# Layernorm, cumulative linear attention, and a capacity-limited top-2 FFN gate

A Trainium2 kernel in Tile, and a series of changes to it. Each change is traced through the code, then its result is given.

The kernel normalises 4096 token rows in eight blocks of 512, transposes them on the PE, and splits each operand of `products` into two float32r parts so that three matmuls form one fp32-accurate product. The first loop computes keys, values and the running sum of their products for each block, stores that sum to the DRAM tile `kvs`, copies `x` to `out` and collects router logits in `lg`. `routing` then ranks tokens per expert and scatters a permutation to `lst`, with selected tokens first and each token's weight beside its id. The second loop takes the first 2048 slots in four blocks, gathers their `x` and `kvs` rows, runs the FFN, query and output projections, and scatters the sums back to `out`. Tile pools rotate the buffers, and Tile generates waits from the recorded reads and writes of each tile.

## The reference

~~~python
import numpy as np
import jax
import jax.numpy as jnp
def _softmax(x, axis=-1):
    return jax.nn.softmax(x, axis=axis)
def _gelu(x):
    return jax.nn.gelu(x, approximate=True)
def _silu(x):
    return jax.nn.silu(x)
def _sigmoid(x):
    return jax.nn.sigmoid(x)
def _layernorm(x, axis=-1, eps=1e-05):
    m = jnp.mean(x, axis=axis, keepdims=True)
    v = jnp.var(x, axis=axis, keepdims=True)
    return (x - m) / jnp.sqrt(v + eps)
def _scatter_add(tgt, idx, src, axis=0):
    return tgt.at[idx].add(src)
def _segment_sum(src, seg, n):
    return jax.ops.segment_sum(src, seg, n)
kernel_name = 'mk_recurrent_d1_jaxref_r2_9564ea'
def setup_inputs(seed: int=0):
    np.random.seed(seed)
    _w = jnp.asarray
    def _L0_attn_setup():
        import jax, jax.numpy as jnp
        import numpy as np
        D_MODEL = 1024
        N_HEADS = 16
        HEAD_DIM = D_MODEL // N_HEADS
        SCALE = HEAD_DIM ** (-0.5)
        key = jax.random.key(seed)
        ks = jax.random.split(key, 9)
        B, L, D = (4, 2048, D_MODEL)
        s = 1.0 / np.sqrt(D)
        inp = {'x': jax.random.normal(ks[0], (B, L, D), dtype=jnp.float32)}
        inp['Wq'] = jax.random.normal(ks[1], (D, D), dtype=jnp.float32) * s
        inp['bq'] = jnp.zeros((D,), dtype=jnp.float32)
        inp['Wk'] = jax.random.normal(ks[2], (D, D), dtype=jnp.float32) * s
        inp['bk'] = jnp.zeros((D,), dtype=jnp.float32)
        inp['Wv'] = jax.random.normal(ks[3], (D, D), dtype=jnp.float32) * s
        inp['bv'] = jnp.zeros((D,), dtype=jnp.float32)
        inp['Wo'] = jax.random.normal(ks[4], (D, D), dtype=jnp.float32) * s
        inp['bo'] = jnp.zeros((D,), dtype=jnp.float32)
        return inp
    _L0_attn_in = _L0_attn_setup()
    def _L0_ffn_setup():
        import jax, jax.numpy as jnp
        import numpy as np
        E = 8
        K = 2
        CAP = 256
        H = 1024
        F = 4096
        key = jax.random.key(seed)
        ks = jax.random.split(key, 6)
        inp = {'hidden_states': jax.random.normal(ks[0], (2, 512, H), jnp.float32), 'router_w': jax.random.normal(ks[1], (E, H), jnp.float32) * (0.01 / np.sqrt(H)), 'w1': jax.random.normal(ks[2], (F, H), jnp.float32) * (1.0 / np.sqrt(H)), 'b1': jax.random.normal(ks[3], (F,), jnp.float32) * 0.01, 'w2': jax.random.normal(ks[4], (H, F), jnp.float32) * (1.0 / np.sqrt(F)), 'b2': jax.random.normal(ks[5], (H,), jnp.float32) * 0.01}
        return inp
    _L0_ffn_in = _L0_ffn_setup()
    _d = {'L0_attn_x': _L0_attn_in['x'], 'L0_attn_Wq': _L0_attn_in['Wq'], 'L0_attn_bq': _L0_attn_in['bq'], 'L0_attn_Wk': _L0_attn_in['Wk'], 'L0_attn_bk': _L0_attn_in['bk'], 'L0_attn_Wv': _L0_attn_in['Wv'], 'L0_attn_bv': _L0_attn_in['bv'], 'L0_attn_Wo': _L0_attn_in['Wo'], 'L0_attn_bo': _L0_attn_in['bo'], 'L0_ffn_router_w': _L0_ffn_in['router_w'], 'L0_ffn_w1': _L0_ffn_in['w1'], 'L0_ffn_b1': _L0_ffn_in['b1'], 'L0_ffn_w2': _L0_ffn_in['w2'], 'L0_ffn_b2': _L0_ffn_in['b2']}
    _x0 = _d['L0_attn_x']
    _d['L0_attn_x'] = jax.random.normal(jax.random.fold_in(jax.random.key(seed), 1), (4, 1024, 1024), dtype=_x0.dtype)
    del _x0
    return _d
def reference(L0_attn_x, L0_attn_Wq, L0_attn_bq, L0_attn_Wk, L0_attn_bk, L0_attn_Wv, L0_attn_bv, L0_attn_Wo, L0_attn_bo, L0_ffn_router_w, L0_ffn_w1, L0_ffn_b1, L0_ffn_w2, L0_ffn_b2):
    def _L0_attn_ref(x, Wq, bq, Wk, bk, Wv, bv, Wo, bo):
        import jax, jax.numpy as jnp
        import numpy as np
        D_MODEL = 1024
        N_HEADS = 16
        HEAD_DIM = D_MODEL // N_HEADS
        SCALE = HEAD_DIM ** (-0.5)
        B, L, D = x.shape
        H, Hd = (N_HEADS, HEAD_DIM)
        q = jnp.einsum('bld,ed->ble', x, Wq) + bq
        k = jnp.einsum('bld,ed->ble', x, Wk) + bk
        v = jnp.einsum('bld,ed->ble', x, Wv) + bv
        phi_q = jax.nn.elu(q) + 1.0
        phi_k = jax.nn.elu(k) + 1.0
        phi_q = phi_q.reshape(B, L, H, Hd)
        phi_k = phi_k.reshape(B, L, H, Hd)
        v = v.reshape(B, L, H, Hd)
        kv_sum = jnp.cumsum(phi_k * v, axis=1)
        context = (phi_q * kv_sum).reshape(B, L, D) * SCALE
        return jnp.einsum('bld,ed->ble', context, Wo) + bo
    def _L0_ffn_ref(hidden_states, router_w, w1, b1, w2, b2):
        import jax, jax.numpy as jnp
        import numpy as np
        E = 8
        K = 2
        CAP = 256
        H = 1024
        F = 4096
        orig_shape = hidden_states.shape
        x = hidden_states.reshape(-1, H)
        N = x.shape[0]
        logits = x @ router_w.T
        probs = jax.nn.softmax(logits, axis=-1)
        top_p, top_i = jax.lax.top_k(probs, K)
        expert_flat = top_i.T.reshape(-1)
        probs_flat = top_p.T.reshape(-1)
        token_idx = jnp.tile(jnp.arange(N), K)
        onehot = (expert_flat[:, None] == jnp.arange(E)[None, :]).astype(jnp.int32)
        pos = jnp.take_along_axis(jnp.cumsum(onehot, axis=0), expert_flat[:, None], axis=1)[:, 0] - 1
        keep = pos < CAP
        dest = expert_flat * CAP + pos
        dest_m = jnp.where(keep, dest, E * CAP)
        buf = jnp.zeros((E * CAP, H), x.dtype).at[dest_m].set(x[token_idx], mode='drop')
        h = jax.nn.gelu(buf @ w1.T + b1, approximate=False) @ w2.T + b2
        gathered = jnp.where(keep[:, None], h[jnp.where(keep, dest, 0)], 0.0) * probs_flat[:, None]
        out = jnp.zeros_like(x).at[token_idx].add(gathered)
        return out.reshape(orig_shape)
    x = L0_attn_x
    xn = _layernorm(x, axis=-1)
    s = _L0_attn_ref(xn, L0_attn_Wq, L0_attn_bq, L0_attn_Wk, L0_attn_bk, L0_attn_Wv, L0_attn_bv, L0_attn_Wo, L0_attn_bo)
    g = _silu(_L0_ffn_ref(xn, L0_ffn_router_w, L0_ffn_w1, L0_ffn_b1, L0_ffn_w2, L0_ffn_b2))
    x = x + s * g
    return x
_drawn_inputs = setup_inputs
def setup_inputs(seed=0):
    import zlib
    import numpy as np
    out = dict(_drawn_inputs(seed))
    spreads = {'L0_attn_bq': (0.0, 0.432),
     'L0_attn_bk': (0.0, 0.333),
     'L0_attn_bv': (0.0, 0.1),
     'L0_attn_bo': (0.0, 2.0)}
    factors = {'L0_ffn_b1': 8.0, 'L0_ffn_b2': 8.0}
    for name, (base, spread) in spreads.items():
        noise = np.random.default_rng([zlib.crc32(name.encode()), seed]).standard_normal(out[name].shape)
        drawn = base * np.exp(spread * noise) if base else spread * noise
        out[name] = jnp.asarray(drawn.astype(out[name].dtype))
    for name, factor in factors.items():
        out[name] = (out[name] * factor).astype(out[name].dtype)
    return out
~~~

## The kernel

This version passes the check below.

~~~python
from contextlib import ExitStack
import concourse.bass as bass
import concourse.tile as tile
from concourse import bass_isa, mybir
from concourse._compat import with_exitstack
from concourse.masks import make_identity, make_upper_triangular
F32 = mybir.dt.float32
F32R = mybir.dt.float32r
BF16 = mybir.dt.bfloat16
I32 = mybir.dt.int32
AF = mybir.ActivationFunctionType
ALU = mybir.AluOpType
AX = mybir.AxisListType
PSUM = bass.MemoryType.PSUM
DRAM = bass.MemoryType.DRAM
P = 128
NT = 4096
D = 1024
NF = 4096
NE = 8
CAP = 256
NSEL = NE * CAP
L = 1024
BT = 512
NJ = BT // P
DC = D // P
NQ = 4
NC = NT // P
EPS = 1e-5
@with_exitstack
def kernel_body(
    ctx: ExitStack,
    tc: tile.TileContext,
    x: bass.AP,
    wq: bass.AP,
    wk: bass.AP,
    wv: bass.AP,
    wo: bass.AP,
    w1: bass.AP,
    w2: bass.AP,
    rw: bass.AP,
    bias: bass.AP,
    out: bass.AP,
):
    nc = tc.nc
    cp = ctx.enter_context(tc.tile_pool(name="const", bufs=1))
    big = ctx.enter_context(tc.tile_pool(name="big", bufs=1))
    wp = ctx.enter_context(tc.tile_pool(name="wp", bufs=3))
    tp = ctx.enter_context(tc.tile_pool(name="tp", bufs=2))
    dp = ctx.enter_context(tc.tile_pool(name="dp", bufs=1, space=DRAM))
    mmp = ctx.enter_context(tc.tile_pool(name="mmp", bufs=4, space=PSUM))
    trp = ctx.enter_context(tc.tile_pool(name="trp", bufs=2, space=PSUM))
    kvs = dp.tile([NT, D], F32, name="kvs")
    lst = dp.tile([NT, 2], I32, name="lst")
    ident = cp.tile([P, P], F32, name="ident")
    make_identity(nc, ident)
    tri = cp.tile([P, P], BF16, name="tri")
    make_upper_triangular(nc, tri, val=1.0, diag=True)
    ones_b = cp.tile([P, P], BF16, name="ones_b")
    nc.gpsimd.memset(ones_b, 1.0)
    ones = cp.tile([P, BT], F32, name="ones")
    nc.gpsimd.memset(ones, 1.0)
    mhalf = cp.tile([P, NJ], F32, name="mhalf")
    nc.gpsimd.memset(mhalf, -0.5)
    ssum = cp.tile([2 * NE, NE], F32, name="ssum")
    nc.gpsimd.tensor_tensor(
        ssum, ident[: 2 * NE, 0:NE], ident[: 2 * NE, NE : 2 * NE], ALU.add
    )
    bs = cp.tile([P, 5 * DC + NF // P], F32, name="bs")
    nc.scalar.dma_start(bs, bias)
    bq, bk, bv, bo, b2 = (bs[:, i * DC : (i + 1) * DC] for i in range(5))
    b1 = bs[:, 5 * DC :]
    rw_raw = cp.tile([P, DC, NE], F32, name="rw_raw")
    nc.scalar.dma_start(rw_raw, rw)
    rws = cp.tile([P, DC, P], F32R, name="rws")
    nc.gpsimd.memset(rws.bitcast(F32), 0.0)
    nc.scalar.copy(rws[:, :, 0:NE], rw_raw)
    nc.vector.tensor_tensor(
        rws[:, :, NE : 2 * NE], rw_raw, rws[:, :, 0:NE].bitcast(F32), ALU.subtract
    )
    lg = cp.tile([P, NE, NC], F32, name="lg")
    carry = cp.tile([P, DC], F32, name="carry")
    lastf = cp.tile([P, 1], F32, name="lastf")
    lasti = cp.tile([P, 1], I32, name="lasti")
    def piece(src, n):
        wr = wp.tile([P, DC, P], F32, tag="wr", name=f"wr_{n}")
        nc.sync.dma_start(wr, src)
        ws = wp.tile([P, 2, DC, P], F32R, tag="ws", name=f"ws_{n}")
        nc.scalar.copy(ws[:, 0], wr)
        nc.vector.tensor_tensor(ws[:, 1], wr, ws[:, 0].bitcast(F32), ALU.subtract)
        return ws
    def products(ps, ws, mv, first, last, c0=0, c1=BT):
        for k in range(DC):
            nc.tensor.matmul(
                ps, ws[:, 0, k], mv[:, 0, k, c0:c1], start=first and k == 0, stop=False
            )
            nc.tensor.matmul(ps, ws[:, 0, k], mv[:, 1, k, c0:c1], start=False, stop=False)
            nc.tensor.matmul(
                ps, ws[:, 1, k], mv[:, 0, k, c0:c1], start=False, stop=last and k == DC - 1
            )
    def split(dst, src):
        nc.scalar.copy(dst[0], src)
        nc.vector.tensor_tensor(dst[1], src, dst[0].bitcast(F32), ALU.subtract)
    def norm_rows(xin, n):
        st = tp.tile([P, 2, 6], F32, tag="st", name=f"st_{n}")
        for h in range(2):
            nc.vector.bn_stats(st[:, h], xin[:, h * 512 : (h + 1) * 512])
        mv = tp.tile([P, 2], F32, tag="mv", name=f"mv_{n}")
        nc.vector.bn_aggr(mv, st)
        ve = tp.tile([P, 1], F32, tag="ve", name=f"ve_{n}")
        nc.vector.tensor_scalar(ve, mv[:, 1:2], EPS, None, ALU.add)
        r = tp.tile([P, 1], F32, tag="r", name=f"r_{n}")
        nc.gpsimd.tensor_tensor(r, ve, mhalf[:, 0:1], ALU.pow)
        t = tp.tile([P, 1], F32, tag="nt", name=f"nt_{n}")
        nc.vector.scalar_tensor_tensor(t, r, r, ve, ALU.mult, ALU.mult)
        nc.vector.tensor_scalar(t, t, -0.5, 1.5, ALU.mult, ALU.add)
        nc.vector.tensor_tensor(r, r, t, ALU.mult)
        xn = tp.tile([P, D], F32, tag="xn", name=f"xn_{n}")
        nc.vector.tensor_scalar(xn, xin, mv[:, 0:1], r, ALU.subtract, ALU.mult)
        return xn
    def transposed(src, n):
        pt = trp.tile([P, DC, P], F32, tag="tr", name=f"pt_{n}")
        for k in range(DC):
            nc.tensor.transpose(pt[:, k], src[:, k * P : (k + 1) * P], ident)
        return pt
    def prep(xt, xin, j, n):
        pt = transposed(norm_rows(xin, n), n)
        cols = slice(j * P, (j + 1) * P)
        split((xt[:, 0, :, cols], xt[:, 1, :, cols]), pt)
    def load_rows(b, j):
        xin = tp.tile([P, D], F32, tag="xin", bufs=3, name=f"xin_{b}_{j}")
        r0 = b * BT + j * P
        nc.sync.dma_start(xin, x[r0 : r0 + P, :])
        nc.scalar.dma_start(out[r0 : r0 + P, :], xin)
        return xin
    def router(xt, b):
        pl = mmp.tile([P, BT], F32, tag="mm", name=f"pl_{b}")
        for k in range(DC):
            for h in range(2):
                nc.tensor.matmul(
                    pl, rws[:, k], xt[:, h, k], start=k == 0 and h == 0, stop=k == DC - 1 and h == 1
                )
        lt = tp.tile([2 * NE, BT], F32, tag="t512", bufs=5, name=f"lt_{b}")
        nc.scalar.copy(lt, pl[: 2 * NE])
        pr = mmp.tile([P, NJ, NE], F32, tag="mm", name=f"pr_{b}")
        for j in range(NJ):
            nc.tensor.matmul(pr[:, j], lt[:, j * P : (j + 1) * P], ssum, start=True, stop=True)
        nc.vector.tensor_copy(
            lg[:, :, b * NJ : (b + 1) * NJ], pr.rearrange("p j e -> p e j")
        )
    def prep_tasks(xt, b, route=True):
        def one(j):
            prep(xt, load_rows(b, j), j, f"{b}_{j}")
        tasks = [lambda j=j: one(j) for j in range(NJ)]
        if route:
            tasks.append(lambda: router(xt, b))
        return tasks
    def elu1(ps, bcol, n, w):
        kb = tp.tile([P, BT], F32, tag="t512", bufs=5, name=f"kb_{n}")[:, :w]
        nc.scalar.activation(kb, ps, AF.Identity, bias=bcol)
        ex = tp.tile([P, BT], F32, tag="t512", bufs=5, name=f"ex_{n}")[:, :w]
        nc.vector.tensor_scalar(ex, kb, 0.0, None, ALU.min)
        nc.scalar.activation(ex, ex, AF.Exp)
        nc.vector.scalar_tensor_tensor(kb, kb, 1.0, ex, ALU.add, ALU.max)
        return kb
    def kv_chunk(xt, b, e, c0, c1, wks, wvs):
        n = f"{b}_{e}_{c0}"
        w = c1 - c0
        pk = mmp.tile([P, BT], F32, tag="mm", name=f"pk_{n}")[:, :w]
        products(pk, wks, xt, True, True, c0, c1)
        ph = elu1(pk, bk[:, e : e + 1], n, w)
        pv = mmp.tile([P, BT], F32, tag="mm", name=f"pv_{n}")[:, :w]
        products(pv, wvs, xt, True, True, c0, c1)
        nc.vector.scalar_tensor_tensor(ph, pv, bv[:, e : e + 1], ph, ALU.add, ALU.mult)
        ks = tp.tile([P, BT], F32, tag="t512", bufs=5, name=f"ks_{n}")[:, :w]
        fresh = (b * BT + c0) % L == 0
        nc.vector.tensor_tensor_scan(
            ks, ones[:, :w], ph, 0.0 if fresh else carry[:, e : e + 1], ALU.mult, ALU.add
        )
        nc.gpsimd.tensor_copy(carry[:, e : e + 1], ks[:, w - 1 : w])
        nj = w // P
        pt = trp.tile([P, DC, P], F32, tag="tr", name=f"pks_{n}")[:, :nj]
        for j in range(nj):
            nc.tensor.transpose(pt[:, j], ks[:, j * P : (j + 1) * P], ident)
        sg = tp.tile([P, NJ, P], F32, tag="t512", bufs=5, name=f"sg_{n}")[:, :nj]
        nc.scalar.copy(sg, pt)
        r0 = b * BT + c0
        nc.scalar.dma_start(
            kvs[r0 : r0 + w, e * P : (e + 1) * P].rearrange("(j p) e -> p j e", p=P), sg
        )
    def kv_block(xt, b, c0, c1, tasks):
        tasks = list(tasks)
        for e in range(DC):
            wks = piece(wk[e], f"k{b}_{c0}_{e}")
            wvs = piece(wv[e], f"v{b}_{c0}_{e}")
            kv_chunk(xt, b, e, c0, c1, wks, wvs)
            for _ in range(2):
                if tasks:
                    tasks.pop(0)()
        for t in tasks:
            t()
    def routing(rp):
        def t3(name, dt=F32):
            return rp.tile([P, NE, NC], dt, name=name)
        def over_e(a):
            return a.rearrange("p e c -> p c e")
        def wide(a):
            return a.unsqueeze(1).to_broadcast([P, NE, NC])
        rank = t3("rank")
        nc.gpsimd.iota(
            rank, pattern=[[-1, NE], [0, NC]], base=NE, channel_multiplier=0,
            allow_small_or_imprecise_dtypes=True,
        )
        tid_i = rp.tile([P, NC], I32, name="tid_i")
        nc.gpsimd.iota(tid_i, pattern=[[P, NC]], base=0, channel_multiplier=1)
        tid = rp.tile([P, NC], F32, name="tid")
        nc.gpsimd.tensor_copy(tid, tid_i)
        keep_on = rp.tile([P, NE, 2 * NC], F32, name="keep_on")
        nc.gpsimd.memset(keep_on, 1.0)
        nc.gpsimd.memset(keep_on[:, :, 0:1], 0.0)
        oh = rp.tile([P, NE, 2, NC], BF16, name="oh")
        m1 = rp.tile([P, NC], F32, name="m1")
        mx = rp.tile([P, NC], F32, name="mx")
        key = t3("key")
        lg2 = t3("lg2")
        for k in range(2):
            src = lg if k == 0 else lg2
            top = m1 if k == 0 else mx
            nc.vector.tensor_reduce(top, over_e(src), AX.X, ALU.max)
            nc.vector.tensor_tensor(key, src, wide(top), ALU.is_equal)
            nc.vector.tensor_tensor(key, key, rank, ALU.mult)
            km = rp.tile([P, NC], F32, name=f"km{k}")
            nc.vector.tensor_reduce(km, over_e(key), AX.X, ALU.max)
            nc.vector.tensor_tensor(oh[:, :, k], key, wide(km), ALU.is_equal)
            if k == 0:
                nc.vector.scalar_tensor_tensor(
                    lg2, oh[:, :, 0], -3.0e38, lg, ALU.mult, ALU.add
                )
        ex = t3("exl")
        nc.vector.tensor_tensor(ex, lg, wide(m1), ALU.subtract)
        nc.scalar.activation(ex, ex, AF.Exp)
        z = rp.tile([P, NC], F32, name="z")
        nc.vector.tensor_reduce(z, over_e(ex), AX.X, ALU.add)
        nc.vector.reciprocal(z, z)
        ohf = oh.rearrange("p e k c -> p (e k c)")
        pp = mmp.tile([P, 512], F32, tag="mm", name="pp")
        nc.tensor.matmul(pp, tri, ohf, start=True, stop=True)
        pa = mmp.tile([P, 512], F32, tag="mm", name="pa")
        nc.tensor.matmul(pa, ones_b, ohf, start=True, stop=True)
        inc = rp.tile([P, 512], F32, name="inc")
        nc.vector.tensor_tensor_scan(
            inc, keep_on.rearrange("p e c -> p (e c)"), pa, 0.0, ALU.mult, ALU.add
        )
        nc.vector.tensor_tensor(inc, inc, pa, ALU.subtract)
        nc.vector.tensor_tensor(inc, inc, pp, ALU.add)
        nc.vector.scalar_tensor_tensor(inc, inc, float(CAP), ohf, ALU.is_le, ALU.mult)
        kept = inc.rearrange("p (e k c) -> p e k c", e=NE, k=2)
        sel = rp.tile([P, NC], F32, name="sel")
        nc.vector.tensor_reduce(sel, kept.rearrange("p e k c -> p c e k"), AX.XY, ALU.max)
        kw = rp.tile([P, NE, 2, NC], F32, name="kw")
        for k in range(2):
            nc.vector.tensor_tensor(kw[:, :, k], kept[:, :, k], ex, ALU.mult)
        cw = rp.tile([P, NC], F32, name="cw")
        nc.vector.tensor_reduce(cw, kw.rearrange("p e k c -> p c e k"), AX.XY, ALU.add)
        row = rp.tile([P, NC, 2], I32, name="row")
        nc.vector.tensor_tensor(row.bitcast(F32)[:, :, 1], cw, z, ALU.mult)
        nc.vector.tensor_copy(row[:, :, 0], tid_i)
        selb = rp.tile([P, NC], BF16, name="selb")
        nc.vector.tensor_copy(selb, sel)
        p2 = mmp.tile([P, 2, NC], F32, tag="mm", name="p2")
        nc.tensor.matmul(p2[:, 0], tri, selb, start=True, stop=True)
        nc.tensor.matmul(p2[:, 1], ones_b, selb, start=True, stop=True)
        it = rp.tile([P, NC], F32, name="it")
        nc.vector.tensor_tensor_scan(it, ones[:, :NC], p2[:, 1], 0.0, ALU.mult, ALU.add)
        at = rp.tile([P, NC], F32, name="at")
        nc.vector.tensor_tensor(at, it, p2[:, 1], ALU.subtract)
        nc.vector.tensor_tensor(at, at, p2[:, 0], ALU.add)
        un = rp.tile([P, NC], F32, name="un")
        nc.vector.tensor_tensor(un, tid, at, ALU.subtract)
        nc.vector.tensor_scalar(un, un, it[:, NC - 1 : NC], None, ALU.add)
        nc.vector.scalar_tensor_tensor(at, at, -1.0, un, ALU.add, ALU.subtract)
        nc.vector.tensor_tensor(at, at, sel, ALU.mult)
        nc.vector.tensor_tensor(at, at, un, ALU.add)
        slot = rp.tile([P, NC], I32, name="slot")
        nc.vector.tensor_copy(slot, at)
        nc.vector.tensor_tensor(tid, tid, sel, ALU.mult)
        lm = rp.tile([P, 1], F32, name="lm")
        nc.vector.tensor_reduce(lm, tid, AX.X, ALU.max)
        nc.gpsimd.partition_all_reduce(lastf, lm, P, bass_isa.ReduceOp.max)
        nc.vector.tensor_copy(lasti, lastf)
        for c in range(NC):
            nc.gpsimd.indirect_dma_start(
                out=lst,
                out_offset=bass.IndirectOffsetOnAxis(ap=slot[:, c : c + 1], axis=0),
                in_=row[:, c],
                in_offset=None,
            )
    def new_xt(n):
        return big.tile([P, 2, DC, BT], F32R, tag="xt", bufs=2, name=f"xt_{n}")
    def new_hc(n):
        return big.tile([P, 2, DC, BT], F32R, tag="hc", bufs=1, name=f"hc_{n}")
    with tc.tile_pool(name="rp", bufs=1) as rp:
        xt = new_xt("0")
        for t in prep_tasks(xt, 0):
            t()
        for b in range(8):
            tasks = []
            nxt = None
            if b < 7:
                nxt = new_xt(f"{b + 1}")
                tasks += prep_tasks(nxt, b + 1)
            else:
                tasks += [lambda: routing(rp)]
            kv_block(xt, b, 0, BT, tasks)
            xt = nxt
    sp = ctx.enter_context(tc.tile_pool(name="sp", bufs=1))
    def sel_index(s):
        it = tp.tile([P, NJ, 2], I32, tag="it", name=f"it_{s}")
        nc.sync.dma_start(
            it, lst[s * BT : (s + 1) * BT, :].rearrange("(j p) w -> p j w", p=P)
        )
        kf = tp.tile([P, NJ], F32, tag="kf", name=f"kf_{s}")
        nc.vector.tensor_copy(kf, it[:, :, 0])
        nc.vector.tensor_scalar(kf, kf, lastf, None, ALU.min)
        ki = tp.tile([P, NJ], I32, tag="ki", name=f"ki_{s}")
        nc.vector.tensor_copy(ki, kf)
        return it, ki
    def gather(src, idx, tag, bufs, n):
        g = tp.tile([P, D], F32, tag=tag, bufs=bufs, name=f"g_{n}")
        nc.gpsimd.indirect_dma_start(
            out=g,
            out_offset=None,
            in_=src,
            in_offset=bass.IndirectOffsetOnAxis(ap=idx, axis=0),
        )
        return g
    def sel_prep_tasks(xt, it, s):
        def one(j):
            xin = gather(x, it[:, j, 0:1], "xin", 3, f"x_{s}_{j}")
            prep(xt, xin, j, f"s{s}_{j}")
        return [lambda j=j: one(j) for j in range(NJ)]
    def kv_tasks(kvt, ki, s):
        def one(j):
            kg = gather(kvs, ki[:, j : j + 1], "xin", 3, f"k_{s}_{j}")
            pt = transposed(kg, f"k_{s}_{j}")
            nc.scalar.copy(kvt[:, :, j * P : (j + 1) * P], pt)
        return [lambda j=j: one(j) for j in range(NJ)]
    def out_tasks(y, it, s):
        def one(j):
            xr = gather(x, it[:, j, 0:1], "xin", 3, f"r_{s}_{j}")
            pt = trp.tile([P, DC, P], F32, tag="tr", name=f"po_{s}_{j}")
            for k in range(DC):
                nc.tensor.transpose(pt[:, k], y[:, k, j * P : (j + 1) * P], ident)
            ot = tp.tile([P, D], F32, tag="xn", name=f"ot_{s}_{j}")
            nc.vector.tensor_tensor(ot, xr, pt.rearrange("p k e -> p (k e)"), ALU.add)
            nc.gpsimd.indirect_dma_start(
                out=out,
                out_offset=bass.IndirectOffsetOnAxis(ap=it[:, j, 0:1], axis=0),
                in_=ot,
                in_offset=None,
            )
        return [lambda j=j: one(j) for j in range(NJ)]
    nblk = NSEL // BT
    it, ki = sel_index(0)
    xt = new_xt("s0")
    for t in sel_prep_tasks(xt, it, 0):
        t()
    tasks = []
    def step():
        if tasks:
            tasks.pop(0)()
    for s in range(nblk):
        cb = sp.tile([P, BT, 2], I32, tag="cb", name=f"cb_{s}")
        nc.sync.dma_start(
            cb.rearrange("p t w -> p (t w)"),
            lst[s * BT : (s + 1) * BT, :].rearrange("t w -> (t w)").partition_broadcast(P),
        )
        cw = cb.bitcast(F32)[:, :, 1]
        kvt = sp.tile([P, DC, BT], F32, tag="kvt", name=f"kvt_{s}")
        tasks += kv_tasks(kvt, ki, s)
        y = sp.tile([P, DC, BT], F32, tag="y", name=f"y_{s}")
        for q in range(NQ):
            h = new_hc(f"{s}_{q}")
            for f in range(DC):
                fc = q * DC + f
                ws = piece(w1[fc], f"a{s}_{fc}")
                ps = mmp.tile([P, BT], F32, tag="mm", name=f"p1_{s}_{fc}")
                products(ps, ws, xt, True, True)
                ge = tp.tile([P, BT], F32, tag="t512", bufs=5, name=f"ge_{s}_{fc}")
                nc.scalar.activation(ge, ps, AF.Gelu, bias=b1[:, fc : fc + 1])
                nc.vector.tensor_copy(h[:, 0, f], ge)
                nc.vector.tensor_tensor(h[:, 1, f], ge, h[:, 0, f].bitcast(F32), ALU.subtract)
                step()
            if q == NQ - 1:
                ct = new_xt(f"c{s}")
                for e in range(DC):
                    ws = piece(wq[e], f"q{s}_{e}")
                    ps = mmp.tile([P, BT], F32, tag="mm", name=f"pq_{s}_{e}")
                    products(ps, ws, xt, True, True)
                    ph = elu1(ps, bq[:, e : e + 1], f"q{s}_{e}", BT)
                    cx = kvt[:, e]
                    nc.vector.scalar_tensor_tensor(
                        cx, ph, (D // 16) ** -0.5, cx, ALU.mult, ALU.mult
                    )
                    nc.vector.tensor_copy(ct[:, 0, e], cx)
                    nc.vector.tensor_tensor(
                        ct[:, 1, e], cx, ct[:, 0, e].bitcast(F32), ALU.subtract
                    )
                    step()
                if s + 1 < nblk:
                    it_n, ki_n = sel_index(s + 1)
                    xt_n = new_xt(f"s{s + 1}")
                    tasks += sel_prep_tasks(xt_n, it_n, s + 1)
            for e in range(DC):
                ws = piece(w2[q, e], f"b{s}_{q}_{e}")
                ps = mmp.tile([P, BT], F32, tag="mm", name=f"p2_{s}_{q}_{e}")
                products(ps, ws, h, True, True)
                if q == 0:
                    nc.scalar.activation(y[:, e], ps, AF.Identity, bias=b2[:, e : e + 1])
                else:
                    nc.vector.tensor_tensor(y[:, e], ps, y[:, e], ALU.add)
                if q == NQ - 1:
                    nc.vector.tensor_tensor(y[:, e], y[:, e], cw, ALU.mult)
                    nc.scalar.activation(y[:, e], y[:, e], AF.Silu)
                step()
        for e in range(DC):
            ws = piece(wo[e], f"o{s}_{e}")
            ps = mmp.tile([P, BT], F32, tag="mm", name=f"po_{s}_{e}")
            products(ps, ws, ct, True, True)
            nc.vector.scalar_tensor_tensor(
                y[:, e], ps, bo[:, e : e + 1], y[:, e], ALU.add, ALU.mult
            )
            step()
        tasks += out_tasks(y, it, s)
        if s + 1 < nblk:
            it, ki, xt = it_n, ki_n, xt_n
    while tasks:
        step()
_INS = ["x", "wq", "wk", "wv", "wo", "w1", "w2", "rw", "bias"]
def _laid_out(**a):
    import numpy as np
    def pieces(w):
        o, i = w.shape
        return np.ascontiguousarray(
            w.reshape(o // P, P, i // P, P).transpose(0, 3, 2, 1)
        )
    def columns(b):
        return b.reshape(-1, P).T
    w2 = a["L0_ffn_w2"]
    return {
        "x": np.ascontiguousarray(a["L0_attn_x"].reshape(NT, D)),
        "wq": pieces(a["L0_attn_Wq"]),
        "wk": pieces(a["L0_attn_Wk"]),
        "wv": pieces(a["L0_attn_Wv"]),
        "wo": pieces(a["L0_attn_Wo"]),
        "w1": pieces(a["L0_ffn_w1"]),
        "w2": np.stack([pieces(w2[:, q * D : (q + 1) * D]) for q in range(NQ)]),
        "rw": np.ascontiguousarray(
            a["L0_ffn_router_w"].reshape(NE, DC, P).transpose(2, 1, 0)
        ),
        "bias": np.ascontiguousarray(
            np.concatenate(
                [
                    columns(a[n])
                    for n in (
                        "L0_attn_bq", "L0_attn_bk", "L0_attn_bv", "L0_attn_bo",
                        "L0_ffn_b2", "L0_ffn_b1",
                    )
                ],
                axis=1,
            )
        ),
    }
def kernel(**inputs):
    import numpy as np
    import concourse.bacc as bacc
    from concourse.bass_utils import run_bass_kernel_spmd
    arrays = _laid_out(**{k: np.asarray(v) for k, v in inputs.items()})
    nc = bacc.Bacc("TRN2", target_bir_lowering=False, num_devices=1)
    args = [
        nc.dram_tensor(f"in_{n}", arrays[n].shape, mybir.dt.from_np(arrays[n].dtype), kind="ExternalInput").ap()
        for n in _INS
    ]
    out = nc.dram_tensor("out_0", (NT, D), F32, kind="ExternalOutput").ap()
    with tile.TileContext(nc) as tc:
        kernel_body(tc, *args, out)
    r = run_bass_kernel_spmd(nc, [{f"in_{n}": arrays[n] for n in _INS}], core_ids=[0])
    return r.results[0]["out_0"].reshape(NT // L, L, D)
~~~

## The check

Each version is built for the chip and then run in the instruction-level simulator with its race detector on. The run must end, and the outputs must be finite and agree with the reference within bounds. A version can fail by a data race (a PSUM bank conflict among them), a semaphore race, a deadlock, NaN or inf, wrong values, a read of memory that it has not written, or a refusal by the build. The simulator fills memory that was never written with NaN and refuses most reads of bytes that still belong to an earlier tile. Tile gives a tile its slot at its first write; tiles of one tag take their slots in the order in which the code first writes them, while other ready work may be reordered; a deadlock over slots is found when the kernel is built.

## Change 1, to the kernel above

~~~diff
--- before.py
+++ after.py
@@ -22,6 +22,7 @@
 NSEL = NE * CAP
 L = 1024
 BT = 512
+HALF = BT // 2
 NJ = BT // P
 DC = D // P
 NQ = 4
@@ -78,6 +79,14 @@
     nc.vector.tensor_tensor(
         rws[:, :, NE : 2 * NE], rw_raw, rws[:, :, 0:NE].bitcast(F32), ALU.subtract
     )
+    zero = cp.tile([P, P], F32, name="zero")
+    nc.vector.memset(zero, 0.0)
+    r0 = 4 * BT + HALF
+    nz = (NT - r0) * D // (P * P)
+    nc.gpsimd.dma_start(
+        kvs[r0:, :].rearrange("n d -> (n d)").rearrange("(p m w) -> p m w", p=P, w=P),
+        zero.unsqueeze(1).to_broadcast([P, nz, P]),
+    )
     lg = cp.tile([P, NE, NC], F32, name="lg")
     carry = cp.tile([P, DC], F32, name="carry")
     lastf = cp.tile([P, 1], F32, name="lastf")
@@ -127,11 +136,12 @@
         pt = transposed(norm_rows(xin, n), n)
         cols = slice(j * P, (j + 1) * P)
         split((xt[:, 0, :, cols], xt[:, 1, :, cols]), pt)
-    def load_rows(b, j):
+    def load_rows(b, j, store=True):
         xin = tp.tile([P, D], F32, tag="xin", bufs=3, name=f"xin_{b}_{j}")
         r0 = b * BT + j * P
         nc.sync.dma_start(xin, x[r0 : r0 + P, :])
-        nc.scalar.dma_start(out[r0 : r0 + P, :], xin)
+        if store:
+            nc.scalar.dma_start(out[r0 : r0 + P, :], xin)
         return xin
     def router(xt, b):
         pl = mmp.tile([P, BT], F32, tag="mm", name=f"pl_{b}")
@@ -148,9 +158,9 @@
         nc.vector.tensor_copy(
             lg[:, :, b * NJ : (b + 1) * NJ], pr.rearrange("p j e -> p e j")
         )
-    def prep_tasks(xt, b, route=True):
+    def prep_tasks(xt, b, route=True, store=True):
         def one(j):
-            prep(xt, load_rows(b, j), j, f"{b}_{j}")
+            prep(xt, load_rows(b, j, store), j, f"{b}_{j}")
         tasks = [lambda j=j: one(j) for j in range(NJ)]
         if route:
             tasks.append(lambda: router(xt, b))
@@ -319,12 +329,7 @@
         nc.sync.dma_start(
             it, lst[s * BT : (s + 1) * BT, :].rearrange("(j p) w -> p j w", p=P)
         )
-        kf = tp.tile([P, NJ], F32, tag="kf", name=f"kf_{s}")
-        nc.vector.tensor_copy(kf, it[:, :, 0])
-        nc.vector.tensor_scalar(kf, kf, lastf, None, ALU.min)
-        ki = tp.tile([P, NJ], I32, tag="ki", name=f"ki_{s}")
-        nc.vector.tensor_copy(ki, kf)
-        return it, ki
+        return it
     def gather(src, idx, tag, bufs, n):
         g = tp.tile([P, D], F32, tag=tag, bufs=bufs, name=f"g_{n}")
         nc.gpsimd.indirect_dma_start(
@@ -339,9 +344,9 @@
             xin = gather(x, it[:, j, 0:1], "xin", 3, f"x_{s}_{j}")
             prep(xt, xin, j, f"s{s}_{j}")
         return [lambda j=j: one(j) for j in range(NJ)]
-    def kv_tasks(kvt, ki, s):
+    def kv_tasks(kvt, it, s):
         def one(j):
-            kg = gather(kvs, ki[:, j : j + 1], "xin", 3, f"k_{s}_{j}")
+            kg = gather(kvs, it[:, j, 0:1], "xin", 3, f"k_{s}_{j}")
             pt = transposed(kg, f"k_{s}_{j}")
             nc.scalar.copy(kvt[:, :, j * P : (j + 1) * P], pt)
         return [lambda j=j: one(j) for j in range(NJ)]
@@ -360,11 +365,34 @@
                 in_offset=None,
             )
         return [lambda j=j: one(j) for j in range(NJ)]
+    with tc.tile_pool(name="rp", bufs=1) as rp:
+        xt = new_xt("0")
+        for t in prep_tasks(xt, 0):
+            t()
+        for b in range(4):
+            nxt = new_xt(f"{b + 1}")
+            tasks = prep_tasks(nxt, b + 1)
+            if b < 3:
+                tasks += prep_tasks(new_hc(f"r{b + 5}"), b + 5)
+            else:
+                tasks += [lambda: routing(rp)]
+            kv_block(xt, b, 0, BT, tasks)
+            xt = nxt
+    it = sel_index(0)
+    xs = new_xt("s0")
+    kv_block(xt, 4, 0, HALF, sel_prep_tasks(xs, it, 0))
+    last = nc.values_load(lasti[0:1, 0:1], min_val=0, max_val=NT - 1)
+    with tc.If(last >= 4 * BT + HALF):
+        kv_block(xt, 4, HALF, BT, [])
+        with tc.If(last >= 5 * BT):
+            for b in range(5, 8):
+                xb = new_hc(f"g{b}")
+                for t in prep_tasks(xb, b, route=False, store=False):
+                    t()
+                kv_block(xb, b, 0, BT, [])
+    xt = xs
+    sp = ctx.enter_context(tc.tile_pool(name="sp", bufs=1))
     nblk = NSEL // BT
-    it, ki = sel_index(0)
-    xt = new_xt("s0")
-    for t in sel_prep_tasks(xt, it, 0):
-        t()
     tasks = []
     def step():
         if tasks:
@@ -377,7 +405,7 @@
         )
         cw = cb.bitcast(F32)[:, :, 1]
         kvt = sp.tile([P, DC, BT], F32, tag="kvt", name=f"kvt_{s}")
-        tasks += kv_tasks(kvt, ki, s)
+        tasks += kv_tasks(kvt, it, s)
         y = sp.tile([P, DC, BT], F32, tag="y", name=f"y_{s}")
         for q in range(NQ):
             h = new_hc(f"{s}_{q}")
@@ -408,7 +436,7 @@
                     )
                     step()
                 if s + 1 < nblk:
-                    it_n, ki_n = sel_index(s + 1)
+                    it_n = sel_index(s + 1)
                     xt_n = new_xt(f"s{s + 1}")
                     tasks += sel_prep_tasks(xt_n, it_n, s + 1)
             for e in range(DC):
@@ -433,7 +461,7 @@
             step()
         tasks += out_tasks(y, it, s)
         if s + 1 < nblk:
-            it, ki, xt = it_n, ki_n, xt_n
+            it, xt = it_n, xt_n
     while tasks:
         step()
 _INS = ["x", "wq", "wk", "wv", "wo", "w1", "w2", "rw", "bias"]
~~~

The change adds a zero fill of the later `kvs` rows and, after the existing eight-block loop, a second pass that routes early and computes late `kvs` rows under `tc.If`, gathering `kvs` by `it`. Two things are to be checked: whether the pools, `zero` and both `rp` and `sp` openings included, fit each partition, and whether the zero fill lands before any `kv_block` store to those rows.

The tiles of `cp`, each padded to 32 bytes, take 8,896 bytes per partition, and `zero` adds 512. `big` has three 32 KiB slots, 98,304 bytes; `wp` takes 36,864; `tp`, without `kf` and `ki`, takes 31,168. That is 175,744. Each `rp` needs 13,280 and closes before the next pool opens. The first `sp` never receives a tile, because the name is rebound before any `sp.tile` call, so it owns no slot. The second holds `cb`, `kvt` and `y`, 36,864 bytes, for a total of 212,608. The Trainium skill's page on SBUF leaves about 208 KiB, so everything fits.

The fill writes rows 2304 to 4095 from the `gpsimd` queue, and `kv_chunk` stores from the `scalar` queue. `kvs` is a pool tile and the fill is traced first, so every overlapping store waits for the fill's completion. The first loop then stores all eight blocks unconditionally, and the second pass rewrites equal values. Every index in `it` meets a finite, correct row, whether or not the `tc.If` bodies run.

Verdict: it passes the check.

Result: the version passed the check.

## Change 2, on top of change 1

~~~diff
--- before.py
+++ after.py
@@ -79,13 +79,13 @@
     nc.vector.tensor_tensor(
         rws[:, :, NE : 2 * NE], rw_raw, rws[:, :, 0:NE].bitcast(F32), ALU.subtract
     )
-    zero = cp.tile([P, P], F32, name="zero")
+    zero = cp.tile([P, HALF], F32, name="zero")
     nc.vector.memset(zero, 0.0)
     r0 = 4 * BT + HALF
-    nz = (NT - r0) * D // (P * P)
+    nz = (NT - r0) * D // (P * HALF)
     nc.gpsimd.dma_start(
-        kvs[r0:, :].rearrange("n d -> (n d)").rearrange("(p m w) -> p m w", p=P, w=P),
-        zero.unsqueeze(1).to_broadcast([P, nz, P]),
+        kvs[r0:, :].rearrange("n d -> (n d)").rearrange("(p m w) -> p m w", p=P, w=HALF),
+        zero.unsqueeze(1).to_broadcast([P, nz, HALF]),
     )
     lg = cp.tile([P, NE, NC], F32, name="lg")
     carry = cp.tile([P, DC], F32, name="carry")
@@ -309,21 +309,6 @@
         return big.tile([P, 2, DC, BT], F32R, tag="xt", bufs=2, name=f"xt_{n}")
     def new_hc(n):
         return big.tile([P, 2, DC, BT], F32R, tag="hc", bufs=1, name=f"hc_{n}")
-    with tc.tile_pool(name="rp", bufs=1) as rp:
-        xt = new_xt("0")
-        for t in prep_tasks(xt, 0):
-            t()
-        for b in range(8):
-            tasks = []
-            nxt = None
-            if b < 7:
-                nxt = new_xt(f"{b + 1}")
-                tasks += prep_tasks(nxt, b + 1)
-            else:
-                tasks += [lambda: routing(rp)]
-            kv_block(xt, b, 0, BT, tasks)
-            xt = nxt
-    sp = ctx.enter_context(tc.tile_pool(name="sp", bufs=1))
     def sel_index(s):
         it = tp.tile([P, NJ, 2], I32, tag="it", name=f"it_{s}")
         nc.sync.dma_start(
~~~

The change removes the first eight-block loop with its early `sp` pool, and widens `zero` from `P` to `HALF` columns so that the fill uses longer runs. Two things are to be checked: whether `zero` at its new width fits in a partition beside the other pools and `sp`, and whether the fill of `kvs` completes before the stores under `tc.If` and the later gathers.

The tiles of `cp`, each padded to 32 bytes, take 8,896 bytes per partition without `zero`: `rws` 4,096, `ones` 2,048, `lg` 1,024 and 1,728 for the rest. `zero` at `[P, HALF]` adds 1,024. `big` has two `xt` slots and one `hc` slot of 32,768, so 98,304; `wp` takes 36,864; `tp` takes 30,720 for `xin`, `xn` and `t512` and 448 for six small tags. The sum is 176,256.

The Trainium skill's page on SBUF gives 224 KiB per partition less 16 KiB of DMA scratch, 212,992 bytes, which leaves at most 36,736. `sp` needs `cb` at 4,096 and `kvt` and `y` at 16,384 each, 36,864 in all, and that is at least 128 too many. `rp` is already closed, so its bytes are counted as free here.

The fill itself is ordered: `kvs` is a pool tile and the fill is traced first, so overlapping stores and later gathers wait for it. Its shape also closes, 128 × 56 × 256 being 1,792 rows of 1,024. The build cannot place `sp`.

Verdict: the build refuses it.

Result: the version was refused by the build.

~~~text
ValueError: Not enough space for pool "sp" with 36 kb per partition, max_allocated=0 in MemoryType.SB. There was 35.71875 kb per partition left
  Pool allocated at kernel.py:379
  line 499, in kernel: kernel_body(tc, *args, out)
~~~

## Change 3, on top of change 1

~~~diff
--- before.py
+++ after.py
@@ -79,14 +79,6 @@
     nc.vector.tensor_tensor(
         rws[:, :, NE : 2 * NE], rw_raw, rws[:, :, 0:NE].bitcast(F32), ALU.subtract
     )
-    zero = cp.tile([P, P], F32, name="zero")
-    nc.vector.memset(zero, 0.0)
-    r0 = 4 * BT + HALF
-    nz = (NT - r0) * D // (P * P)
-    nc.gpsimd.dma_start(
-        kvs[r0:, :].rearrange("n d -> (n d)").rearrange("(p m w) -> p m w", p=P, w=P),
-        zero.unsqueeze(1).to_broadcast([P, nz, P]),
-    )
     lg = cp.tile([P, NE, NC], F32, name="lg")
     carry = cp.tile([P, DC], F32, name="carry")
     lastf = cp.tile([P, 1], F32, name="lastf")
@@ -309,21 +301,6 @@
         return big.tile([P, 2, DC, BT], F32R, tag="xt", bufs=2, name=f"xt_{n}")
     def new_hc(n):
         return big.tile([P, 2, DC, BT], F32R, tag="hc", bufs=1, name=f"hc_{n}")
-    with tc.tile_pool(name="rp", bufs=1) as rp:
-        xt = new_xt("0")
-        for t in prep_tasks(xt, 0):
-            t()
-        for b in range(8):
-            tasks = []
-            nxt = None
-            if b < 7:
-                nxt = new_xt(f"{b + 1}")
-                tasks += prep_tasks(nxt, b + 1)
-            else:
-                tasks += [lambda: routing(rp)]
-            kv_block(xt, b, 0, BT, tasks)
-            xt = nxt
-    sp = ctx.enter_context(tc.tile_pool(name="sp", bufs=1))
     def sel_index(s):
         it = tp.tile([P, NJ, 2], I32, tag="it", name=f"it_{s}")
         nc.sync.dma_start(
~~~

The change removes the zero fill of `kvs` and the first eight-block loop, leaving the early-routing pass with its conditional blocks as the only producer of `kvs`. Two things are to be checked: whether every row index in `it`, padding slots included, names a `kvs` row that has been written on the branch taken, and whether all eight blocks' columns of `lg` are written before `routing` reads them.

`routing` sends the n selected tokens to slots 0 to n−1 and each unselected token to n plus the count of unselected ids below it. `CAP` keeps n at 2,048 or less, and only slots 0 to 2047 are read. If `last` is 2047 or more, ids 0 to `last` contain `last` + 1 − n unselected tokens, enough for all 2048 − n padding slots, so no index exceeds `last`. Otherwise slots 0 to 2047 hold exactly ids 0 to 2047. Rows 0 to 2303 are stored unconditionally. `last >= 4 * BT + HALF` adds rows to 2559, and `last >= 5 * BT` adds the rest. Every index therefore names a written row, and the gathers wait for those stores because `kvs` is a tracked tile.

`router` writes `lg` columns for block 0 ahead of the loop, for blocks 1 to 4 through `nxt`, and for 5 to 7 through `new_hc(f"r{b + 5}")` when `b < 3`. At `b` = 3 the list ends with block 4's `router` and then `routing`. All 32 columns are written, and the read of `lg` waits for them.

Verdict: it passes the check.

Result: the version passed the check.

## Change 4, on top of change 3

~~~diff
--- before.py
+++ after.py
@@ -79,6 +79,14 @@
     nc.vector.tensor_tensor(
         rws[:, :, NE : 2 * NE], rw_raw, rws[:, :, 0:NE].bitcast(F32), ALU.subtract
     )
+    zero = cp.tile([P, P], F32, name="zero")
+    nc.vector.memset(zero, 0.0)
+    r0 = 4 * BT + HALF
+    nz = (NT - r0) * D // (P * P)
+    nc.gpsimd.dma_start(
+        kvs[r0:, :].rearrange("n d -> (n d)").rearrange("(p m w) -> p m w", p=P, w=P),
+        zero.unsqueeze(1).to_broadcast([P, nz, P]),
+    )
     lg = cp.tile([P, NE, NC], F32, name="lg")
     carry = cp.tile([P, DC], F32, name="carry")
     lastf = cp.tile([P, 1], F32, name="lastf")
~~~

The change adds a `[P, P]` tile `zero` and a `gpsimd` DMA that broadcasts it over the `kvs` rows from `4 * BT + HALF` on. Two things are to be checked: whether `zero` fits in a partition beside the other pools once `sp` is open, and whether the fill is ordered before the `kv_block` stores under `tc.If` and before the `kvs` gathers when those are skipped.

`zero` at `[P, P]` takes 512 bytes per partition, which brings `cp` to 9,408 with each tile padded to 32. `big` takes 98,304 for two `xt` slots and one `hc` slot, `wp` 36,864, and `tp` 31,168, for 175,744. `rp` closes before `sp` opens, and `sp` adds 4,096 for `cb` and 16,384 each for `kvt` and `y`. The total is 212,608, against about 212,800 left after the DMA scratch. By this count `sp` fits with about 200 bytes to spare.

The fill's view is 128 × 112 × 128 elements, exactly the 1,792 rows from 2304 on. It is traced ahead of every `kv_block`, and `kvs` is a pool tile, so the stores under `tc.If` wait for its completion as write after write, although they leave from the `scalar` queue. The gathers read `kvs` and wait as well. When both bodies are skipped, `last` is below 2304, and padding slots hold the lowest unselected ids, so no gathered id exceeds 2303. Those rows come from blocks 0 to 3 and the first half of block 4, which the fill does not touch. When the inner body alone is skipped, `last` is at most 2559, no gathered id exceeds it, and the outer body has stored the rows up to there.

Verdict: it passes the check.

Result: the version passed the check.

## Change 5, on top of change 3

~~~diff
--- before.py
+++ after.py
@@ -79,6 +79,13 @@
     nc.vector.tensor_tensor(
         rws[:, :, NE : 2 * NE], rw_raw, rws[:, :, 0:NE].bitcast(F32), ALU.subtract
     )
+    zero = cp.tile([P, D], F32, name="zero")
+    nc.vector.memset(zero, 0.0)
+    r0 = 4 * BT + HALF
+    nc.scalar.dma_start(
+        kvs[r0:, :].rearrange("(n p) d -> p n d", p=P),
+        zero.unsqueeze(1).to_broadcast([P, (NT - r0) // P, D]),
+    )
     lg = cp.tile([P, NE, NC], F32, name="lg")
     carry = cp.tile([P, DC], F32, name="carry")
     lastf = cp.tile([P, 1], F32, name="lastf")
~~~

The change adds a `[P, D]` tile `zero` and a DMA on the scalar queue that writes it, one full row per run, over the `kvs` rows from `4 * BT + HALF` on. Two things are to be checked: whether the fill completes before the `kv_block` stores issued on that same queue, and whether `zero` fits in a partition beside the other pools once `sp` is open.

The fill and the stores in `kv_chunk` both leave through `nc.scalar.dma_start`. The Trainium skill's page on DMA says that a later DMA on one queue may finish its write before an earlier one, so the shared queue does not order the two writes. What orders them is `kvs` itself: it is a pool tile, the fill is traced first, and each overlapping store waits for the fill's full completion count. The shapes agree, `[128, 14, 1024]` on both sides for 1,792 rows. This place holds.

`zero` at `[P, D]` takes 4,096 bytes per partition. The other tiles of `cp`, padded to 32 bytes, take 8,896; `big` takes 98,304, `wp` 36,864 and `tp` 31,168. Together that is 179,328. A partition has 224 KiB less 16 KiB of DMA scratch, 212,992 bytes, so at most 33,664 remain after `rp` has closed. `sp` asks for `cb` at 4,096 and `kvt` and `y` at 16,384 each, 36,864 in all. It is at least 3,200 bytes short, and the build cannot place the pool.

Verdict: the build refuses it.

Result: the version was refused by the build.

~~~text
ValueError: Not enough space for pool "sp" with 36 kb per partition, max_allocated=0 in MemoryType.SB. There was 32.71875 kb per partition left
  Pool allocated at kernel.py:378
  line 498, in kernel: kernel_body(tc, *args, out)
~~~
